# Own semaphore for the value-weight load, and a new accumulation order for the routing-rank matmuls in a fused gated cross-attention and top-1 MoE kernel

A Trainium2 kernel in raw Bass, reviewed for correctness before it was run.

## The reference

~~~python
import numpy as np
import jax
import jax.numpy as jnp
def _softmax(x, axis=-1):
    return jax.nn.softmax(x, axis=axis)
def _gelu(x):
    return jax.nn.gelu(x, approximate=True)
def _silu(x):
    return jax.nn.silu(x)
def _sigmoid(x):
    return jax.nn.sigmoid(x)
def _layernorm(x, axis=-1, eps=1e-05):
    m = jnp.mean(x, axis=axis, keepdims=True)
    v = jnp.var(x, axis=axis, keepdims=True)
    return (x - m) / jnp.sqrt(v + eps)
def _scatter_add(tgt, idx, src, axis=0):
    return tgt.at[idx].add(src)
def _segment_sum(src, seg, n):
    return jax.ops.segment_sum(src, seg, n)
kernel_name = 'mk_flamingo_gated_d1_seqx_r4_bbd7c3'
def setup_inputs(seed: int=0):
    np.random.seed(seed)
    _w = jnp.asarray
    def _rec_inputs():
        import jax
        import jax.numpy as jnp
        _rk = jax.random.key(seed)
        x = 7.22e-05 + 1 * jax.random.normal(jax.random.fold_in(_rk, 1), (8, 256, 256), jnp.float32)
        _lenS = 256 - jax.random.randint(jax.random.fold_in(_rk, 7), (8,), 0, max(1, 256 // 4) + 1, jnp.int32)
        _lenS2 = 120 - jax.random.randint(jax.random.fold_in(_rk, 8), (8,), 0, max(1, 120 // 4) + 1, jnp.int32)
        _ctx_1024P = jax.random.normal(jax.random.fold_in(_rk, 11), (8, 16, 256), jnp.float32)
        _ctx_1024c = jax.random.dirichlet(jax.random.fold_in(_rk, 511), 0.3 * jnp.ones((16,), jnp.float32), (8, 120))
        _ctx_1024t = jnp.einsum('bsk,bkd->bsd', _ctx_1024c, _ctx_1024P)
        _ctx_1024t = _ctx_1024t * jax.lax.rsqrt(jnp.mean(jnp.square(_ctx_1024t)) + 1e-12) * 0.953939
        ctx_1024 = -1.52775e-05 + 0.999936 * (_ctx_1024t + 0.3 * jax.random.normal(jax.random.fold_in(_rk, 611), (8, 120, 256), jnp.float32))
        _g = jax.random.normal(jax.random.fold_in(_rk, 9001), (2, 1), jnp.float32)
        _g = jnp.sign(_g) * jnp.maximum(jnp.abs(_g), 1.0) + (_g == 0) * 1.0
        g_xattn = _g[0]
        g_ffn = _g[1]
        return (x, ctx_1024, g_xattn, g_ffn)
    x, ctx_1024, g_xattn, g_ffn = _rec_inputs()
    def _L0_xattn_setup():
        import jax, jax.numpy as jnp
        import numpy as np
        HIDDEN = 256
        key = jax.random.key(seed)
        ks = jax.random.split(key, 8)
        s = 1.0 / np.sqrt(HIDDEN)
        return {'query': jax.random.normal(ks[0], (8, 256, HIDDEN), dtype=jnp.float32), 'ref': jax.random.normal(ks[1], (8, 1024, HIDDEN), dtype=jnp.float32), 'Wq': jax.random.normal(ks[2], (HIDDEN, HIDDEN), dtype=jnp.float32) * s, 'bq': jax.random.normal(ks[3], (HIDDEN,), dtype=jnp.float32) * s, 'Wk': jax.random.normal(ks[4], (HIDDEN, HIDDEN), dtype=jnp.float32) * s, 'bk': jax.random.normal(ks[5], (HIDDEN,), dtype=jnp.float32) * s, 'Wv': jax.random.normal(ks[6], (HIDDEN, HIDDEN), dtype=jnp.float32) * s, 'bv': jax.random.normal(ks[7], (HIDDEN,), dtype=jnp.float32) * s}
    _L0_xattn_all = _L0_xattn_setup()
    _L0_xattn_in = {k: v for k, v in _L0_xattn_all.items() if k in ('Wq', 'bq', 'Wk', 'bk', 'Wv', 'bv')}
    del _L0_xattn_all
    def _L0_ffn_setup():
        import jax, jax.numpy as jnp
        import numpy as np
        S, B, H, I, E = (128, 2, 256, 704, 8)
        key = jax.random.key(seed)
        ks = jax.random.split(key, 5)
        return {'hidden_states': jax.random.normal(ks[0], (S, B, H), dtype=jnp.float32), 'router_w': jax.random.normal(ks[1], (E, H), dtype=jnp.float32) * 0.02, 'gate_w': jax.random.normal(ks[2], (E, I, H), dtype=jnp.float32) * 0.02, 'up_w': jax.random.normal(ks[3], (E, I, H), dtype=jnp.float32) * 0.02, 'down_w': jax.random.normal(ks[4], (E, H, I), dtype=jnp.float32) * 0.02}
    _L0_ffn_all = _L0_ffn_setup()
    _L0_ffn_in = {k: v for k, v in _L0_ffn_all.items() if k in ('router_w', 'gate_w', 'up_w', 'down_w')}
    del _L0_ffn_all
    return {'x': x, 'ctx_1024': ctx_1024, 'g_xattn': g_xattn, 'g_ffn': g_ffn, 'L0_xattn_Wq': _L0_xattn_in['Wq'], 'L0_xattn_bq': _L0_xattn_in['bq'], 'L0_xattn_Wk': _L0_xattn_in['Wk'], 'L0_xattn_bk': _L0_xattn_in['bk'], 'L0_xattn_Wv': _L0_xattn_in['Wv'], 'L0_xattn_bv': _L0_xattn_in['bv'], 'L0_ffn_router_w': _L0_ffn_in['router_w'], 'L0_ffn_gate_w': _L0_ffn_in['gate_w'], 'L0_ffn_up_w': _L0_ffn_in['up_w'], 'L0_ffn_down_w': _L0_ffn_in['down_w']}
def reference(x, ctx_1024, g_xattn, g_ffn, L0_xattn_Wq, L0_xattn_bq, L0_xattn_Wk, L0_xattn_bk, L0_xattn_Wv, L0_xattn_bv, L0_ffn_router_w, L0_ffn_gate_w, L0_ffn_up_w, L0_ffn_down_w):
    import jax
    import jax.numpy as jnp
    def _L0_xattn_ref(query, ref, Wq, bq, Wk, bk, Wv, bv):
        import jax, jax.numpy as jnp
        import numpy as np
        HIDDEN = 256
        norm_fact = 1.0 / np.sqrt(HIDDEN).astype(np.float32)
        Q = query @ Wq + bq
        K = ref @ Wk + bk
        V = ref @ Wv + bv
        scores = jnp.einsum('bqh,bkh->bqk', Q, K)
        attn = jax.nn.softmax(scores, axis=-1) * norm_fact
        return jnp.einsum('bqk,bkh->bqh', attn, V)
    def _L0_ffn_ref(hidden_states, router_w, gate_w, up_w, down_w):
        import jax, jax.numpy as jnp
        import numpy as np
        S, B, H, I, E = (128, 2, 256, 704, 8)
        router_logits = jnp.einsum('sbh,eh->sbe', hidden_states, router_w)
        routing_indices = jnp.argmax(router_logits, axis=-1)
        out = jnp.zeros_like(hidden_states)
        for e in range(E):
            mask = (routing_indices == e)[..., None]
            xe = jnp.where(mask, hidden_states, 0.0)
            g = jnp.einsum('sbh,ih->sbi', xe, gate_w[e])
            u = jnp.einsum('sbh,ih->sbi', xe, up_w[e])
            ye = jnp.einsum('sbi,hi->sbh', jax.nn.silu(g) * u, down_w[e])
            out = out + jnp.where(mask, ye, 0.0)
        return out
    x = x + jnp.tanh(g_xattn[0]) * _L0_xattn_ref(_layernorm(x, axis=-1), ctx_1024, L0_xattn_Wq, L0_xattn_bq, L0_xattn_Wk, L0_xattn_bk, L0_xattn_Wv, L0_xattn_bv)
    x = x + jnp.tanh(g_ffn[0]) * _L0_ffn_ref(_layernorm(x, axis=-1), L0_ffn_router_w, L0_ffn_gate_w, L0_ffn_up_w, L0_ffn_down_w)
    return x
_drawn_inputs = setup_inputs
def setup_inputs(seed=0):
    import zlib
    import numpy as np
    out = dict(_drawn_inputs(seed))
    spreads = {}
    factors = {'L0_xattn_bq': 7.236, 'L0_xattn_bk': 8.0, 'L0_xattn_bv': 8.0}
    for name, (base, spread) in spreads.items():
        noise = np.random.default_rng([zlib.crc32(name.encode()), seed]).standard_normal(out[name].shape)
        drawn = base * np.exp(spread * noise) if base else spread * noise
        out[name] = jnp.asarray(drawn.astype(out[name].dtype))
    for name, factor in factors.items():
        out[name] = (out[name] * factor).astype(out[name].dtype)
    return out
~~~

## The kernel before

This version failed with a semaphore race:

~~~text
SemaphoreRace: PE (I-857) waits for semaphore $109 d_ctx >= 16, which can be met by SP (I-54) (incremented it to 16) and also by SP (I-57) (incremented it to 32): on hardware the wait may pass after either.
~~~

~~~python
from contextlib import ExitStack
import concourse.bass as bass
from concourse import mybir
F32 = mybir.dt.float32
BF16 = mybir.dt.bfloat16
I32 = mybir.dt.int32
U32 = mybir.dt.uint32
ALU = mybir.AluOpType
ACT = mybir.ActivationFunctionType
AX_X = mybir.AxisListType.X
P = 128
B, S, H = 8, 256, 256
K = 120
N = B * S
E, I = 8, 704
C = H // P
TB = S // P
NTOK = N // P
NT = (N + E - 1 + E * (P - 1)) // P
HALF = I // 2
CI = (I + P - 1) // P
LAST = I - (CI - 1) * P
RING = 4
EPS = 1e-5
MAGIC = 0x5F3759DF
NORM = H ** -0.5
def flamingo_moe(nc, x, ctxT, g_x, g_f, WqT, WkT, Wv, bv, WrT, Wgu, Wd, WdL, out):
    with ExitStack() as stack:
        def sb(name, shape, dt=F32):
            return stack.enter_context(nc.sbuf_tensor(name, shape, dt))
        def sem(name):
            return stack.enter_context(nc.semaphore(name))
        rows = nc.dram_tensor("x1_rows", (N + 1, H), F32, kind="Internal").ap()
        wgu = sb("wgu", [P, E, C, 4, HALF])
        wd = sb("wd", [P, E, CI, H])
        ctx_sb = sb("ctx_sb", [P, C, B * K])
        wqT = sb("wqT", [P, C, H + 1])
        wkT = sb("wkT", [P, C, H + 1])
        wv = sb("wv", [P, C, H])
        wrT = sb("wrT", [P, C, E])
        bvb = sb("bvb", [P, H])
        gates = sb("gates", [P, 2])
        tg = sb("tg", [P, 2])
        tgn = sb("tgn", [P, 1])
        bvt = bvb
        wrc = sb("wrc", [P, C, E])
        mean_w = sb("mean_w", [P, P])
        ident = sb("ident", [P, P])
        ones_row = sb("ones_row", [1, P])
        tri = sb("tri", [P, P], BF16)
        ones_b = sb("ones_b", [P, P], BF16)
        iota_p = sb("iota_p", [P, 1])
        iota_lo = sb("iota_lo", [P, P], BF16)
        iota_hi = sb("iota_hi", [P, 1, NT])
        iota_t = sb("iota_t", [P, NTOK, 1])
        iota_e = sb("iota_e", [P, 1, E])
        starts = sb("starts", [P, NT, 1])
        zrow = sb("zrow", [1, H])
        MT = sb("MT", [P, C, H + 1])
        wqbk = sb("wqbk", [P, C + 1])
        A = sb("A", [P, C, B * K])
        brow = sb("brow", [P, B * K])
        V = sb("V", [P, B, H])
        xin = sb("xin", [P, NTOK, H])
        st1 = sb("st1", [P, NTOK, 6])
        mv1 = sb("mv1", [P, NTOK, 2])
        rs1 = sb("rs1", [P, NTOK])
        nm1 = sb("nm1", [P, NTOK])
        nwt = sb("nwt", [P, 4, NTOK])
        xn = sb("xn", [P, TB, H])
        xnT = sb("xnT", [P, C, S])
        negmax = sb("negmax", [P, NTOK])
        ssum = sb("ssum", [P, NTOK])
        rsum = sb("rsum", [P, NTOK])
        prob = sb("prob", [P, TB, K])
        pT = sb("pT", [K, S])
        x1 = sb("x1", [P, 2, TB, H])
        st2 = sb("st2", [P, NTOK, 6])
        mv2 = sb("mv2", [P, NTOK, 2])
        rs2 = sb("rs2", [P, 2, NTOK])
        x1T = wkT[:, :, 0:H]
        top8 = sb("top8", [P, NTOK, 8])
        idx8 = sb("idx8", [P, NTOK, 8], U32)
        pick = sb("pick", [P, NTOK])
        oh = sb("oh", [P, NTOK, E], BF16)
        cnt = sb("cnt", [P, 5, E])
        cnt_i = sb("cnt_i", [P, 2, E], I32)
        slot = sb("slot", [P, NTOK])
        slot_i = sb("slot_i", [P, 3, NTOK], I32)
        slot_f = sb("slot_f", [P, 2, NTOK])
        tabf = sb("tabf", [P, NT])
        stat = sb("stat", [P, 2, NT])
        tab2 = sb("tab2", [P, NT])
        table = sb("table", [P, NT], I32)
        exf = sb("exf", [P, NT])
        expert = sb("expert", [P, NT], I32)
        free_x = xin[:].rearrange("p t h -> p (t h)")
        free_a = A[:].rearrange("p c n -> p (c n)")
        def part(room, start, *dims):
            size = 1
            for d in dims:
                size *= d
            names = " ".join("abc"[:len(dims)])
            view = room[:, start:start + size]
            if len(dims) > 1:
                view = view.rearrange(f"p ({names}) -> p {names}", **dict(zip("abc", dims)))
            return view, start + size
        free_c = ctx_sb[:].rearrange("p c n -> p (c n)")
        ohhi, at = part(free_c, 0, NTOK, NT)
        ohlo, _ = part(free_c[:, at:at + NTOK * P // 2].bitcast(BF16), 0, NTOK, P)
        at += NTOK * P // 2
        uv, _ = part(free_c[:, at:at + NTOK * NT].bitcast(BF16), 0, NTOK, 2, NT)
        ohlo_f, _ = part(V[:].rearrange("p b h -> p (b h)"), 0, NTOK, P)
        rsel, _ = part(brow[:], 0, NTOK, 2 * NT)
        free_q = wqT[:].rearrange("p c n -> p (c n)")
        past, at = part(free_q, 0, NT, E)
        rk, at = part(free_q, at, NTOK, E)
        xg, at = part(free_x, 0, RING, H)
        og, at = part(free_x, at, RING, H)
        xh, at = part(free_x, at, 2, H)
        xhT, at = part(free_x, at, 2, C, P)
        sg, at = part(free_x, at, I)
        hm, at = part(free_a, 0, I)
        hT, at = part(free_a, at, CI, P)
        ps = stack.enter_context(nc.psum_tensor("ps", [P, 8, 512], F32))
        d_x = [sem(f"d_x{i}") for i in range(B)]
        d_wq, d_ctx, d_sm, d_g = sem("d_wq"), sem("d_ctx"), sem("d_sm"), sem("d_g")
        d_w = [sem(f"d_w{e}") for e in range(E)]
        w_ready = sem("w_ready")
        k_pool = sem("k_pool")
        a_tg, v_tg = sem("a_tg"), sem("v_tg")
        t_mt, a_mt = sem("t_mt"), sem("a_mt")
        t_v, v_v = sem("t_v"), sem("v_v")
        t_a, a_a = sem("t_a"), sem("a_a")
        t_br, a_br = sem("t_br"), sem("a_br")
        v_chain = sem("v_chain")
        v_st1 = sem("v_st1")
        a_xn, t_t1, a_xnT = sem("a_xn"), sem("t_t1"), sem("a_xnT")
        t_s, v_max, a_exp = sem("t_s"), sem("v_max"), sem("a_exp")
        t_t2, a_pT, t_pv = sem("t_t2"), sem("a_pT"), sem("t_pv")
        v_x1, v_aggr = sem("v_x1"), sem("v_aggr")
        d_row = [sem("d_row0"), sem("d_row1")]
        d_zrow = sem("d_zrow")
        t_t3, a_x1T = sem("t_t3"), sem("a_x1T")
        t_wr, v_wrc = sem("t_wr"), sem("v_wrc")
        a_lo, v_rsel, t_stat, v_stat = sem("a_lo"), sem("v_rsel"), sem("t_stat"), sem("v_stat")
        v_sort = sem("v_sort")
        t_lg, v_oh = sem("t_lg"), sem("v_oh")
        t_rk, v_lo, t_tab, v_tab, v_exp = sem("t_rk"), sem("v_lo"), sem("t_tab"), sem("v_tab"), sem("v_exp")
        d_gath = [sem(f"d_gath{r}") for r in range(RING)]
        d_scat = [sem(f"d_scat{r}") for r in range(RING)]
        a_xh, t_tx, a_xhT = sem("a_xh"), sem("t_tx"), sem("a_xhT")
        t_gu, a_sg, v_h = sem("t_gu"), sem("a_sg"), sem("v_h")
        t_th, a_hT, v_hT = sem("t_th"), sem("a_hT"), sem("v_hT")
        t_y, v_out = sem("t_y"), sem("v_out")
        idle = {n: sem(f"idle_{n}") for n in ("pe", "act", "dve", "pool", "sp")}
        def after(eng, name, s, value):
            if isinstance(value, int):
                if value > 0:
                    eng.wait_ge(s, value)
            else:
                eng.wait_ge(s, value)
                eng.sem_inc(idle[name], 1)
        block = stack.enter_context(nc.Block())
        @block.sync
        def _(sp):
            def ap(t, c):
                return t.rearrange("(c p) n -> p c n", c=c)
            sp.dma_start(wkT[:], ap(WkT, C)).then_inc(d_wq, 16)
            sp.dma_start(wqT[:], ap(WqT, C)).then_inc(d_wq, 16)
            sp.dma_start(ctx_sb[:], ap(ctxT, C)).then_inc(d_ctx, 16)
            xv = x.rearrange("b (t p) h -> b p t h", p=P)
            for b in range(B):
                if b == 2:
                    sp.dma_start(wv[:], ap(Wv, C)).then_inc(d_ctx, 16)
                sp.dma_start(xin[:, TB * b:TB * b + TB, :], xv[b]).then_inc(d_x[b], 16)
            for e in range(E):
                sp.dma_start(wgu[:, e].rearrange("p c g n -> p (c g n)"), Wgu[e]).then_inc(d_w[e], 16)
                sp.dma_start(wd[:, e, 0:CI - 1, :].rearrange("p c n -> p (c n)"), Wd[e]).then_inc(d_w[e], 16)
                sp.dma_start(wd[0:LAST, e, CI - 1, :], WdL[e]).then_inc(d_w[e], 16)
            sp.wait_ge(k_pool, 1)
            sp.dma_start(rows[N:N + 1, :], zrow[:]).then_inc(d_zrow, 16)
            rv = rows[0:N].rearrange("(b t p) h -> b p t h", p=P, t=TB)
            for i in range(B):
                sp.wait_ge(v_x1, i + 1)
                sp.dma_start(rv[i], x1[:, i % 2]).then_inc(d_row[i % 2], 16)
            for e in range(E):
                sp.wait_ge(d_w[e], 48)
                sp.sem_inc(w_ready, 1)
        @block.gpsimd
        def _(pool):
            kinds = [
                lambda: pool.memset(zrow[:], 0.0),
                lambda: pool.memset(ident[:], 0.0),
                lambda: pool.memset(tri[:], 1.0),
                lambda: pool.memset(ones_b[:], 1.0),
                lambda: pool.memset(ones_row[:], 1.0),
                lambda: pool.memset(mean_w[:], 1.0 / H),
            ]
            for make in kinds:
                make().then_inc(k_pool, 1)
            fl = dict(allow_small_or_imprecise_dtypes=True)
            pool.wait_ge(k_pool, 6)
            pool.affine_select(out=ident[:], in_=ident[:], compare_op=ALU.not_equal, fill=1.0, base=0,
                               pattern=[[-1, P]], channel_multiplier=1).then_inc(k_pool, 1)
            pool.affine_select(out=tri[:], in_=tri[:], compare_op=ALU.is_gt, fill=0.0, base=0,
                               pattern=[[1, P]], channel_multiplier=-1).then_inc(k_pool, 1)
            pool.iota(iota_p[:], pattern=[[0, 1]], base=0, channel_multiplier=1, **fl).then_inc(k_pool, 1)
            pool.iota(iota_lo[:], pattern=[[1, P]], base=0, channel_multiplier=0, **fl).then_inc(k_pool, 1)
            pool.iota(iota_e[:].rearrange("p a b -> p (a b)"), pattern=[[1, E]], base=0, channel_multiplier=0, **fl).then_inc(k_pool, 1)
            pool.iota(iota_hi[:].rearrange("p a b -> p (a b)"), pattern=[[1, NT]], base=0, channel_multiplier=0, **fl).then_inc(k_pool, 1)
            pool.iota(iota_t[:].rearrange("p a b -> p (a b)"), pattern=[[1, NTOK]], base=-NTOK, channel_multiplier=0, **fl).then_inc(k_pool, 1)
            pool.iota(starts[:].rearrange("p a b -> p (a b)"), pattern=[[P, NT]], base=0, channel_multiplier=0, **fl).then_inc(k_pool, 1)
            for par in range(2):
                pool.wait_ge(d_row[par], 16 * (B // 2))
            pool.wait_ge(d_zrow, 16)
            pool.wait_ge(v_tab, 1)
            idx = table
            def gather(j):
                pool.indirect_dma_start(
                    out=xg[:, j % RING, :], out_offset=None, in_=rows,
                    in_offset=bass.IndirectOffsetOnAxis(ap=idx[:, j:j + 1], axis=0)).then_inc(d_gath[j % RING], 16)
            def scatter(j):
                pool.indirect_dma_start(
                    out=out, out_offset=bass.IndirectOffsetOnAxis(ap=idx[:, j:j + 1], axis=0),
                    in_=og[:, j % RING, :], in_offset=None, bounds_check=N - 1,
                    oob_is_err=False).then_inc(d_scat[j % RING], 16)
            for j in range(RING):
                gather(j)
            for j in range(NT):
                pool.wait_ge(v_out, j + 1)
                if j + RING < NT:
                    gather(j + RING)
                scatter(j)
            for r in range(RING):
                pool.wait_ge(d_scat[r], 16 * len(range(r, NT, RING)))
        @block.scalar
        def _(act):
            act.dma_start(gates[:, 0:1], g_x.to_broadcast([P, 1])).then_inc(d_g, 16)
            act.dma_start(gates[:, 1:2], g_f.to_broadcast([P, 1])).then_inc(d_g, 16)
            act.dma_start(bvb[:], bv.to_broadcast([P, H])).then_inc(d_sm, 16)
            act.dma_start(wrT[:], WrT.rearrange("(c p) n -> p c n", c=C)).then_inc(d_sm, 16)
            act.wait_ge(d_g, 32)
            act.activation(tg[:], gates[:], ACT.Tanh).then_inc(a_tg, 1)
            act.wait_ge(t_mt, 1)
            for m in range(C):
                act.activation(MT[:, m, :], ps[:, 4 + m, 0:H + 1], ACT.Copy).then_inc(a_mt, 1)
            act.activation(wqbk[:, 0:C], ps[:, 4, 300:300 + C], ACT.Copy, scale=-1.0).then_inc(a_mt, 1)
            act.activation(wqbk[0:1, C:C + 1], ps[0:1, 5, 300:301], ACT.Copy, scale=-1.0).then_inc(a_mt, 1)
            def norm1(i):
                act.wait_ge(v_st1, 1 if i < 2 else 2)
                if i:
                    act.wait_ge(t_t1, i)
                for k in range(TB):
                    t = TB * i + k
                    ins = act.activation(xn[:, k, :], xin[:, t, :], ACT.Identity,
                                         scale=rs1[:, t:t + 1], bias=nm1[:, t:t + 1])
                ins.then_inc(a_xn, 1)
            def turned1(i):
                act.wait_ge(t_t1, i + 1)
                if i:
                    act.wait_ge(t_s, i)
                act.activation(xnT[:].rearrange("p c s -> p (c s)"), ps[:, 0, :], ACT.Copy).then_inc(a_xnT, 1)
            def exps(i):
                act.wait_ge(v_max, i + 1)
                if i:
                    act.wait_ge(t_t2, i)
                for k in range(TB):
                    t = TB * i + k
                    ins = act.activation(prob[:, k, :], ps[:, 2, K * k:K * k + K], ACT.Exp, scale=-1.0,
                                         bias=negmax[:, t:t + 1], accum_out=ssum[:, t:t + 1])
                ins.then_inc(a_exp, 1)
            def turned2(i):
                act.wait_ge(t_t2, i + 1)
                if i:
                    act.wait_ge(t_pv, i)
                act.activation(pT[:], ps[0:K, 3, 0:S], ACT.Copy).then_inc(a_pT, 1)
            def turned3(i):
                act.wait_ge(t_t3, i + 1)
                if i:
                    act.wait_ge(t_lg, i)
                act.activation(x1T, ps[:, 1, :].rearrange("p (c s) -> p c s", c=C), ACT.Copy).then_inc(a_x1T, 1)
            norm1(0)
            act.wait_ge(a_mt, C + 2)
            for q in range(4):
                n, m = q // 2, q % 2
                act.wait_ge(t_a, q + 1)
                act.activation(A[:, m, 480 * n:480 * n + 480], ps[:, q, 0:480], ACT.Identity, scale=-1.0,
                               bias=wqbk[:, m:m + 1]).then_inc(a_a, 1)
            for n in range(2):
                act.wait_ge(t_br, n + 1)
                act.activation(brow[0:1, 480 * n:480 * n + 480], ps[0:1, 6 + n, 0:480], ACT.Identity, scale=-1.0,
                               bias=wqbk[0:1, C:C + 1]).then_inc(a_br, 1)
            turned1(0)
            norm1(1)
            for i in range(B):
                exps(i)
                if i + 1 < B:
                    turned1(i + 1)
                if i:
                    turned3(i - 1)
                turned2(i)
                if i + 2 < B:
                    norm1(i + 2)
            turned3(B - 1)
            act.wait_ge(v_lo, 1)
            act.activation(ohlo_f, ohlo, ACT.Copy).then_inc(a_lo, 1)
            def gathered(m, q):
                j = 4 * m + 3 + q
                r = (3 + q) % RING
                after(act, "act", d_gath[r], 16 * (m + (3 + q) // RING + 1))
                after(act, "act", t_tx, j - 1)
                act.activation(xh[:, (3 + q) % 2, :], xg[:, r, 0:H], ACT.Identity,
                               scale=stat[:, 0, bass.ds(j, 1)], bias=stat[:, 1, bass.ds(j, 1)]).then_inc(a_xh, 1)
            def turned_x(m, q):
                j = 4 * m + 3 + q
                after(act, "act", t_tx, j + 1)
                after(act, "act", t_gu, 4 * (j - 1))
                act.activation(xhT[:, (3 + q) % 2].rearrange("p c t -> p (c t)"), ps[:, 7, 0:H],
                               ACT.Copy).then_inc(a_xhT, 1)
            def turned_h(m, q):
                j = 4 * m + 3 + q
                after(act, "act", t_th, j + 1)
                after(act, "act", t_y, j)
                act.activation(hT[:, 0:4, :].rearrange("p c t -> p (c t)"), ps[:, 4, :], ACT.Copy).then_inc(a_hT, 1)
            def silus(m, q):
                j = 4 * m + 3 + q
                for half in range(2):
                    after(act, "act", t_gu, 4 * j + 2 * half + 1)
                    after(act, "act", v_h, 2 * (j - 1) + half + 1)
                    act.activation(sg[:, HALF * half:HALF * half + HALF], ps[:, 2 * half, 0:HALF],
                                   ACT.Silu).then_inc(a_sg, 1)
            def tile(m, q, first=False, ahead1=True, ahead2=True):
                if not first:
                    turned_h(m, q - 1)
                if ahead1:
                    turned_x(m, q + 1)
                if ahead2:
                    gathered(m, q + 2)
                silus(m, q)
            act.wait_ge(v_stat, 1)
            gathered(-1, 1)
            turned_x(-1, 1)
            gathered(-1, 2)
            for j in range(3):
                tile(-1, j + 1, first=(j == 0))
            for q in range(4):
                tile(0, q)
            with act.Fori(1, NT // 4 - 1, 1) as m:
                for q in range(4):
                    tile(m, q)
            m = NT // 4 - 1
            for q in range(4):
                tile(m, q, ahead1=(4 * m + 3 + q + 1 < NT), ahead2=(4 * m + 3 + q + 2 < NT))
            turned_h(m, 3)
        @block.tensor
        def _(pe):
            pe.wait_ge(d_wq, 32)
            for m in range(C):
                for c in range(C):
                    pe.matmul(ps[:, 4 + m, 0:H + 1], wkT[:, c, P * m:P * m + P], wqT[:, c, :],
                              start=(c == 0), stop=(c == C - 1))
            for m in range(C):
                for c in range(C):
                    pe.matmul(ps[:, 4, 300 + m:301 + m], wqT[:, c, P * m:P * m + P], wkT[:, c, H:H + 1],
                              start=(c == 0), stop=(c == C - 1))
            for c in range(C):
                last = pe.matmul(ps[0:1, 5, 300:301], wqT[:, c, H:H + 1], wkT[:, c, H:H + 1],
                                 start=(c == 0), stop=(c == C - 1))
            last.then_inc(t_mt, 1)
            pe.wait_ge(d_ctx, 16)
            pe.wait_ge(a_mt, C + 2)
            for q in range(4):
                n, m = q // 2, q % 2
                for c in range(C):
                    last = pe.matmul(ps[:, q, 0:480], MT[:, c, P * m:P * m + P], ctx_sb[:, c, 480 * n:480 * n + 480],
                                     start=(c == 0), stop=(c == C - 1))
                last.then_inc(t_a, 1)
            for n in range(2):
                for c in range(C):
                    last = pe.matmul(ps[0:1, 6 + n, 0:480], MT[:, c, H:H + 1], ctx_sb[:, c, 480 * n:480 * n + 480],
                                     start=(c == 0), stop=(c == C - 1))
                last.then_inc(t_br, 1)
            pe.wait_ge(k_pool, 14)
            pe.wait_ge(d_sm, 32)
            for c in range(C):
                last = pe.matmul(ps[:, 5, 0:E], mean_w[:], wrT[:, c, :], start=(c == 0), stop=(c == C - 1))
            last.then_inc(t_wr, 1)
            def turn1(i):
                pe.wait_ge(a_xn, i + 1)
                if i:
                    pe.wait_ge(a_xnT, i)
                for k in range(TB):
                    for c in range(C):
                        last = pe.transpose(ps[:, 0, S * c + P * k:S * c + P * k + P],
                                            xn[:, k, P * c:P * c + P], ident[:])
                last.then_inc(t_t1, 1)
            def context(i):
                if i:
                    pe.wait_ge(v_v, i)
                for c in range(C):
                    last = pe.matmul(ps[0:K, 6, 0:H], ctx_sb[:, c, K * i:K * i + K], wv[:, c, :],
                                     start=(c == 0), stop=(c == C - 1))
                last.then_inc(t_v, 1)
            def scores(i):
                pe.wait_ge(a_xnT, i + 1)
                if i:
                    pe.wait_ge(a_exp, i)
                for k in range(TB):
                    for c in range(C):
                        pe.matmul(ps[:, 2, K * k:K * k + K], xnT[:, c, P * k:P * k + P],
                                  A[:, c, K * i:K * i + K], start=(c == 0), stop=False)
                    last = pe.matmul(ps[:, 2, K * k:K * k + K], ones_row[:], brow[0:1, K * i:K * i + K],
                                     start=False, stop=True)
                last.then_inc(t_s, 1)
            def turn2(i):
                pe.wait_ge(a_exp, i + 1)
                if i:
                    pe.wait_ge(a_pT, i)
                for k in range(TB):
                    last = pe.transpose(ps[0:K, 3, P * k:P * k + P], prob[:, k, :], ident[:])
                last.then_inc(t_t2, 1)
            def values(i):
                pe.wait_ge(a_pT, i + 1)
                pe.wait_ge(v_v, i + 1)
                if i:
                    pe.wait_ge(v_x1, i)
                for k in range(TB):
                    last = pe.matmul(ps[:, 4, H * k:H * k + H], pT[:, P * k:P * k + P], V[0:K, i, :],
                                     start=True, stop=True)
                last.then_inc(t_pv, 1)
            def turn3(i):
                pe.wait_ge(v_x1, i + 1)
                if i:
                    pe.wait_ge(a_x1T, i)
                for k in range(TB):
                    for c in range(C):
                        last = pe.transpose(ps[:, 1, S * c + P * k:S * c + P * k + P],
                                            x1[:, i % 2, k, P * c:P * c + P], ident[:])
                last.then_inc(t_t3, 1)
            def logits(i):
                pe.wait_ge(a_x1T, i + 1)
                pe.wait_ge(v_wrc, 1)
                if i:
                    pe.wait_ge(v_oh, i)
                for k in range(TB):
                    for c in range(C):
                        last = pe.matmul(ps[:, 5, E * k:E * k + E], x1T[:, c, P * k:P * k + P], wrc[:, c, :],
                                         start=(c == 0), stop=(c == C - 1))
                last.then_inc(t_lg, 1)
            pe.wait_ge(a_a, 4)
            turn1(0)
            pe.wait_ge(a_br, 2)
            pe.wait_ge(d_ctx, 32)
            context(0)
            for i in range(B):
                scores(i)
                if i + 1 < B:
                    turn1(i + 1)
                if i:
                    turn3(i - 1)
                turn2(i)
                if i + 1 < B:
                    context(i + 1)
                values(i)
                if i:
                    logits(i - 1)
            turn3(B - 1)
            logits(B - 1)
            pe.wait_ge(v_sort, 1)
            pe.matmul(ps[:, 0, 0:NTOK * E], tri[:], oh[:].rearrange("p t e -> p (t e)"), start=True, stop=False)
            for t in range(NTOK - 1):
                pe.matmul(ps[:, 0, E * (t + 1):E * NTOK].rearrange("p (t e) -> p t e", e=E), ones_b[:],
                          oh[:, t:t + 1, :].to_broadcast([P, NTOK - 1 - t, E]), start=False, stop=(t == NTOK - 2),
                          skip_group_check=True)
            for t in range(NTOK):
                last = pe.matmul(ps[:, 1, 0:E], ones_b[:], oh[:, t, :], start=(t == 0), stop=(t == NTOK - 1))
            last.then_inc(t_rk, 1)
            pe.wait_ge(v_lo, 1)
            for t in range(NTOK):
                last = pe.matmul(ps[:, 2, 0:2 * NT], ohlo[:, t, :], uv[:, t].rearrange("p a n -> p (a n)"),
                                 start=(t == 0), stop=(t == NTOK - 1))
            last.then_inc(t_tab, 1)
            pe.wait_ge(a_lo, 1)
            pe.wait_ge(v_rsel, 1)
            for t in range(NTOK):
                last = pe.matmul(ps[:, 3, 0:2 * NT], ohlo_f[:, t, :], rsel[:, t, :], start=(t == 0), stop=(t == NTOK - 1))
            last.then_inc(t_stat, 1)
            pe.wait_ge(v_exp, 1)
            def turn_x(m, q):
                j = 4 * m + 3 + q
                after(pe, "pe", a_xh, j + 1)
                after(pe, "pe", a_xhT, j)
                for c in range(C):
                    last = pe.transpose(ps[:, 7, P * c:P * c + P], xh[:, (3 + q) % 2, P * c:P * c + P], ident[:])
                last.then_inc(t_tx, 1)
            def turn_h(m, q):
                j = 4 * m + 3 + q
                after(pe, "pe", v_h, 2 * (j + 1))
                after(pe, "pe", a_hT, j)
                after(pe, "pe", v_hT, j)
                for c in range(CI):
                    rows_ = P if c < CI - 1 else LAST
                    last = pe.transpose(ps[0:rows_, 4 + c // 4, P * (c % 4):P * (c % 4) + P],
                                        hm[:, P * c:P * c + rows_], ident[:])
                last.then_inc(t_th, 1)
            def up(m, q):
                j = 4 * m + 3 + q
                e = pe.value_load(expert[0:1, bass.ds(j, 1)], min_val=0, max_val=E - 1)
                after(pe, "pe", w_ready, e + 1)
                after(pe, "pe", a_xhT, j + 1)
                for g in range(4):
                    for c in range(C):
                        last = pe.matmul(ps[:, g, 0:HALF], xhT[:, (3 + q) % 2, c, :],
                                         wgu[:, bass.ds(e, 1), c, g, :].rearrange("p o n -> p (o n)"),
                                         start=(c == 0), stop=(c == C - 1))
                    last.then_inc(t_gu, 1)
            def down(m, q):
                j = 4 * m + 3 + q
                e = pe.value_load(expert[0:1, bass.ds(j, 1)], min_val=0, max_val=E - 1)
                after(pe, "pe", a_hT, j + 1)
                after(pe, "pe", v_hT, j + 1)
                after(pe, "pe", v_out, j)
                for c in range(CI):
                    rows_ = P if c < CI - 1 else LAST
                    last = pe.matmul(ps[:, 6, 0:H], hT[0:rows_, c, :],
                                     wd[0:rows_, bass.ds(e, 1), c, :].rearrange("p o n -> p (o n)"),
                                     start=(c == 0), stop=(c == CI - 1))
                last.then_inc(t_y, 1)
            def tile(m, q, first=False, ahead=True):
                if not first:
                    turn_h(m, q - 1)
                if ahead:
                    turn_x(m, q + 1)
                up(m, q)
                if not first:
                    down(m, q - 1)
            turn_x(-1, 1)
            for j in range(3):
                tile(-1, j + 1, first=(j == 0))
            for q in range(4):
                tile(0, q)
            with pe.Fori(1, NT // 4 - 1, 1) as m:
                for q in range(4):
                    tile(m, q)
            m = NT // 4 - 1
            for q in range(4):
                tile(m, q, ahead=(4 * m + 3 + q + 1 < NT))
            turn_h(m, 3)
            down(m, 3)
        @block.vector
        def _(dve):
            chained = [0]
            def link(ins):
                chained[0] += 1
                ins.then_inc(v_chain, 1)
                dve.wait_ge(v_chain, chained[0])
            def newton(chain, var, mean, rs, nm, n):
                ve, y, a = nwt[:, 0, 0:n], nwt[:, 1, 0:n], nwt[:, 2, 0:n]
                chain(dve.tensor_scalar(ve, var, EPS, None, ALU.add))
                chain(dve.tensor_scalar(nwt[:, 3, 0:n].bitcast(I32), ve.bitcast(I32), 1, None, ALU.logical_shift_right))
                chain(dve.tensor_scalar(y.bitcast(I32), nwt[:, 3, 0:n].bitcast(I32), -1.0, float(MAGIC), ALU.mult, ALU.add))
                for step in range(3):
                    chain(dve.tensor_tensor(a, y, y, ALU.mult))
                    chain(dve.tensor_tensor(a, a, ve, ALU.mult))
                    chain(dve.tensor_scalar(a, a, -0.5, 1.5, ALU.mult, ALU.add))
                    chain(dve.tensor_tensor(rs if step == 2 else y, a, y, ALU.mult))
                return dve.scalar_tensor_tensor(out=nm, in0=mean, scalar=-1.0, in1=rs, op0=ALU.mult, op1=ALU.mult)
            for lo, hi in ((0, 2), (2, B)):
                for b in range(lo, hi):
                    dve.wait_ge(d_x[b], 16)
                    for k in range(TB):
                        ins = dve.bn_stats(st1[:, TB * b + k, :], xin[:, TB * b + k, :])
                link(ins)
                t = slice(TB * lo, TB * hi)
                for n in range(TB * lo, TB * hi):
                    ins = dve.bn_aggr(mv1[:, n, :], st1[:, n, :])
                link(ins)
                newton(link, mv1[:, t, 1], mv1[:, t, 0], rs1[:, t], nm1[:, t], TB * (hi - lo)).then_inc(v_st1, 1)
                if lo == 0:
                    dve.wait_ge(a_tg, 1)
                    link(dve.tensor_scalar(tgn[:], tg[:, 0:1], NORM, None, ALU.mult))
                    dve.wait_ge(d_sm, 32)
                    link(dve.tensor_scalar(bvt[:], bvb[:], tgn[:, 0:1], None, ALU.mult))
            dve.wait_ge(t_wr, 1)
            for c in range(C):
                ins = dve.tensor_tensor(wrc[:, c, :], wrT[:, c, :], ps[:, 5, 0:E], ALU.subtract)
            ins.then_inc(v_wrc, 1)
            def context(i):
                dve.wait_ge(t_v, i + 1)
                dve.scalar_tensor_tensor(out=V[0:K, i, :], in0=ps[0:K, 6, 0:H], scalar=tgn[0:K, 0:1], in1=bvt[0:K, :],
                                         op0=ALU.mult, op1=ALU.add).then_inc(v_v, 1)
            def minima(i):
                dve.wait_ge(t_s, i + 1)
                dve.tensor_reduce(negmax[:, TB * i:TB * i + TB], ps[:, 2, 0:TB * K].rearrange("p (t k) -> p t k", k=K),
                                  AX_X, ALU.min).then_inc(v_max, 1)
            def residual(i):
                dve.wait_ge(a_exp, i + 1)
                link(dve.reciprocal(rsum[:, TB * i:TB * i + TB], ssum[:, TB * i:TB * i + TB]))
                dve.wait_ge(t_pv, i + 1)
                if i >= 2:
                    dve.wait_ge(d_row[i % 2], 16 * (i // 2))
                    dve.wait_ge(t_t3, i - 1)
                for k in range(TB):
                    t = TB * i + k
                    ins = dve.scalar_tensor_tensor(out=x1[:, i % 2, k, :], in0=ps[:, 4, H * k:H * k + H],
                                                   scalar=rsum[:, t:t + 1], in1=xin[:, t, :],
                                                   op0=ALU.mult, op1=ALU.add)
                ins.then_inc(v_x1, 1)
            def statistics(i):
                dve.wait_ge(v_x1, i + 1)
                for k in range(TB):
                    ins = dve.bn_stats(st2[:, TB * i + k, :], x1[:, i % 2, k, :])
                link(ins)
                for k in range(TB):
                    ins = dve.bn_aggr(mv2[:, TB * i + k, :], st2[:, TB * i + k, :])
                ins.then_inc(v_aggr, 1)
            def route(i):
                dve.wait_ge(t_lg, i + 1)
                for k in range(TB):
                    ins = dve.max(top8[:, TB * i + k, :], ps[:, 5, E * k:E * k + E])
                link(ins)
                for k in range(TB):
                    ins = dve.max_index(idx8[:, TB * i + k, :], top8[:, TB * i + k, :], ps[:, 5, E * k:E * k + E])
                ins.then_inc(v_oh, 1)
            dve.wait_ge(k_pool, 14)
            context(0)
            for i in range(B):
                if i:
                    residual(i - 1)
                minima(i)
                if i:
                    statistics(i - 1)
                if i + 1 < B:
                    context(i + 1)
                if i:
                    route(i - 1)
            residual(B - 1)
            statistics(B - 1)
            route(B - 1)
            dve.wait_ge(v_oh, B)
            link(dve.tensor_copy(pick[:], idx8[:, :, 0]))
            dve.tensor_tensor(oh[:], iota_e[:].to_broadcast([P, NTOK, E]), pick[:].unsqueeze(2).to_broadcast([P, NTOK, E]),
                              ALU.is_equal).then_inc(v_sort, 1)
            dve.wait_ge(v_aggr, B)
            newton(link, mv2[:, :, 1], mv2[:, :, 0], rs2[:, 0, :], rs2[:, 1, :], NTOK).then_inc(v_aggr, 1)
            dve.wait_ge(v_sort, 1)
            dve.wait_ge(t_rk, 1)
            n_of, padded, ends, offs = cnt[:, 0, :], cnt[:, 1, :], cnt[:, 2, :], cnt[:, 3, :]
            link(dve.tensor_scalar(n_of, ps[:, 1, 0:E], 1.0, float(P - 1), ALU.max, ALU.add))
            link(dve.tensor_copy(cnt_i[:, 0, :], n_of))
            link(dve.tensor_scalar(cnt_i[:, 1, :], cnt_i[:, 0, :], 7, 7, ALU.logical_shift_right, ALU.logical_shift_left))
            link(dve.tensor_copy(padded, cnt_i[:, 1, :]))
            link(dve.memset(cnt[:, 4, :], 0.0))
            link(dve.tensor_tensor_scan(ends, padded, cnt[:, 4, :], 0.0, ALU.add, ALU.add))
            link(dve.tensor_tensor(offs, ends, padded, ALU.subtract))
            link(dve.tensor_tensor(rk[:], ps[:, 0, 0:NTOK * E].rearrange("p (t e) -> p t e", e=E),
                                   cnt[:, 3:4, :].to_broadcast([P, NTOK, E]), ALU.add))
            link(dve.tensor_tensor(rk[:], rk[:], oh[:], ALU.mult))
            link(dve.tensor_reduce(slot[:], rk[:], AX_X, ALU.add))
            link(dve.tensor_copy(slot_i[:, 0, :], slot[:]))
            dve.tensor_scalar(slot_i[:, 1, :], slot_i[:, 0, :], P - 1, None, ALU.bitwise_and)
            link(dve.tensor_scalar(slot_i[:, 2, :], slot_i[:, 0, :], 7, None, ALU.logical_shift_right))
            link(dve.tensor_copy(slot_f[:], slot_i[:, 1:3, :]))
            for t in range(NTOK):
                dve.tensor_scalar(ohlo[:, t, :], iota_lo[:], slot_f[:, 0, t:t + 1], None, ALU.is_equal)
            link(dve.tensor_tensor(ohhi[:], iota_hi[:].to_broadcast([P, NTOK, NT]), slot_f[:, 1, :].unsqueeze(2).to_broadcast([P, NTOK, NT]), ALU.is_equal))
            dve.tensor_tensor(uv[:, :, 0, :], ohhi[:], iota_t[:].to_broadcast([P, NTOK, NT]), ALU.mult)
            dve.tensor_scalar(uv[:, :, 1, :], ohhi[:], iota_p[:, 0:1], None, ALU.mult).then_inc(v_lo, 1)
            link(dve.tensor_tensor(past[:], starts[:].to_broadcast([P, NT, E]), cnt[:, 2:3, :].to_broadcast([P, NT, E]), ALU.is_ge))
            link(dve.tensor_reduce(exf[:], past[:], AX_X, ALU.add))
            dve.tensor_scalar(expert[:], exf[:], float(E - 1), None, ALU.min).then_inc(v_exp, 1)
            dve.wait_ge(t_tab, 1)
            link(dve.tensor_scalar(tabf[:], ps[:, 2, 0:NT], float(P), float(N), ALU.mult, ALU.add))
            link(dve.tensor_tensor(tab2[:], tabf[:], ps[:, 2, NT:2 * NT], ALU.add))
            dve.tensor_copy(table[:], tab2[:]).then_inc(v_tab, 1)
            dve.wait_ge(v_aggr, B + 1)
            for n in range(2):
                ins = dve.tensor_tensor(rsel[:, :, NT * n:NT * n + NT], ohhi,
                                        rs2[:, n, :].unsqueeze(2).to_broadcast([P, NTOK, NT]), ALU.mult)
            ins.then_inc(v_rsel, 1)
            dve.wait_ge(t_stat, 1)
            dve.tensor_copy(stat[:].rearrange("p a n -> p (a n)"), ps[:, 3, 0:2 * NT]).then_inc(v_stat, 1)
            def turned_h(m, q):
                j = 4 * m + 3 + q
                after(dve, "dve", t_th, j + 1)
                after(dve, "dve", t_y, j)
                dve.tensor_copy(hT[:, 4, :], ps[:, 5, 0:P])
                dve.tensor_copy(hT[0:LAST, 5, :], ps[0:LAST, 5, P:2 * P]).then_inc(v_hT, 1)
            def gated(m, q):
                j = 4 * m + 3 + q
                for half in range(2):
                    after(dve, "dve", a_sg, 2 * j + half + 1)
                    after(dve, "dve", t_gu, 4 * j + 2 * half + 2)
                    after(dve, "dve", t_th, j)
                    n = slice(HALF * half, HALF * half + HALF)
                    dve.tensor_tensor(hm[:, n], sg[:, n], ps[:, 2 * half + 1, 0:HALF], ALU.mult).then_inc(v_h, 1)
            def finish(m, q):
                j = 4 * m + 3 + q
                r = (3 + q) % RING
                after(dve, "dve", t_y, j + 1)
                after(dve, "dve", d_scat[r], 16 * (m + (3 + q) // RING))
                dve.scalar_tensor_tensor(out=og[:, r, :], in0=ps[:, 6, 0:H], scalar=tg[:, 1:2], in1=xg[:, r, 0:H],
                                         op0=ALU.mult, op1=ALU.add).then_inc(v_out, 1)
            def tile(m, q, first=False):
                if not first:
                    turned_h(m, q - 1)
                gated(m, q)
                if not first:
                    finish(m, q - 1)
            for j in range(3):
                tile(-1, j + 1, first=(j == 0))
            for q in range(4):
                tile(0, q)
            with dve.Fori(1, NT // 4, 1) as m:
                for q in range(4):
                    tile(m, q)
            m = NT // 4 - 1
            turned_h(m, 3)
            finish(m, 3)
def kernel(x, ctx_1024, g_xattn, g_ffn, L0_xattn_Wq, L0_xattn_bq, L0_xattn_Wk, L0_xattn_bk, L0_xattn_Wv,
           L0_xattn_bv, L0_ffn_router_w, L0_ffn_gate_w, L0_ffn_up_w, L0_ffn_down_w):
    import numpy as np
    import concourse.bacc as bacc
    from concourse.bass_utils import run_bass_kernel_spmd
    def arr(a):
        return np.ascontiguousarray(a)
    gate, up, down = (np.asarray(a) for a in (L0_ffn_gate_w, L0_ffn_up_w, L0_ffn_down_w))
    gu = np.stack([gate.reshape(E, 2, HALF, C, P), up.reshape(E, 2, HALF, C, P)], axis=2)
    gu = gu.transpose(0, 5, 4, 1, 2, 3).reshape(E, P, C * 4 * HALF)
    dT = down.transpose(0, 2, 1)
    cut = (CI - 1) * P
    arrays = {
        "x": x, "ctxT": np.asarray(ctx_1024).reshape(B * K, H).T,
        "g_x": np.asarray(g_xattn).reshape(1, 1), "g_f": np.asarray(g_ffn).reshape(1, 1),
        "WqT": np.concatenate([np.asarray(L0_xattn_Wq).T, np.asarray(L0_xattn_bq).reshape(H, 1)], axis=1),
        "WkT": np.concatenate([np.asarray(L0_xattn_Wk).T, np.asarray(L0_xattn_bk).reshape(H, 1)], axis=1),
        "Wv": L0_xattn_Wv, "bv": np.asarray(L0_xattn_bv).reshape(1, H),
        "WrT": np.asarray(L0_ffn_router_w).T, "Wgu": gu,
        "Wd": dT[:, :cut].reshape(E, CI - 1, P, H).transpose(0, 2, 1, 3).reshape(E, P, (CI - 1) * H),
        "WdL": dT[:, cut:],
    }
    arrays = {f"in_{k}": arr(a) for k, a in arrays.items()}
    nc = bacc.Bacc("TRN2", target_bir_lowering=False, num_devices=1)
    args = [nc.dram_tensor(k, a.shape, mybir.dt.from_np(a.dtype), kind="ExternalInput").ap() for k, a in arrays.items()]
    out = nc.dram_tensor("out", (N, H), F32, kind="ExternalOutput").ap()
    flamingo_moe(nc, *args, out)
    r = run_bass_kernel_spmd(nc, [arrays], core_ids=[0])
    return r.results[0]["out"].reshape(B, S, H)
~~~

## The change

The kernel fuses gated cross-attention with a top-1 mixture of experts: tokens are ranked within their expert on PE, gathered 128 at a time by slot, run through the expert and scattered back. This revision gives the `wv` load a semaphore of its own, `d_wv`, so that `d_ctx` counts only the context load and each PE wait has one possible source. It also reorders the rank group in PSUM bank 0. The cross-tile `ones_b` products now open the group, and the triangular within-tile product over all 128 columns closes it.

~~~diff
--- before.py
+++ after.py
@@ -123,9 +123,9 @@
         hm, at = part(free_a, 0, I)
         hT, at = part(free_a, at, CI, P)
         ps = stack.enter_context(nc.psum_tensor("ps", [P, 8, 512], F32))
         d_x = [sem(f"d_x{i}") for i in range(B)]
-        d_wq, d_ctx, d_sm, d_g = sem("d_wq"), sem("d_ctx"), sem("d_sm"), sem("d_g")
+        d_wv, d_wq, d_ctx, d_sm, d_g = sem("d_wv"), sem("d_wq"), sem("d_ctx"), sem("d_sm"), sem("d_g")
         d_w = [sem(f"d_w{e}") for e in range(E)]
         w_ready = sem("w_ready")
         k_pool = sem("k_pool")
         a_tg, v_tg = sem("a_tg"), sem("v_tg")
@@ -171,9 +171,9 @@
             sp.dma_start(ctx_sb[:], ap(ctxT, C)).then_inc(d_ctx, 16)
             xv = x.rearrange("b (t p) h -> b p t h", p=P)
             for b in range(B):
                 if b == 2:
-                    sp.dma_start(wv[:], ap(Wv, C)).then_inc(d_ctx, 16)
+                    sp.dma_start(wv[:], ap(Wv, C)).then_inc(d_wv, 16)
                 sp.dma_start(xin[:, TB * b:TB * b + TB, :], xv[b]).then_inc(d_x[b], 16)
             for e in range(E):
                 sp.dma_start(wgu[:, e].rearrange("p c g n -> p (c g n)"), Wgu[e]).then_inc(d_w[e], 16)
                 sp.dma_start(wd[:, e, 0:CI - 1, :].rearrange("p c n -> p (c n)"), Wd[e]).then_inc(d_w[e], 16)
@@ -450,9 +450,9 @@
                 last.then_inc(t_lg, 1)
             pe.wait_ge(a_a, 4)
             turn1(0)
             pe.wait_ge(a_br, 2)
-            pe.wait_ge(d_ctx, 32)
+            pe.wait_ge(d_wv, 16)
             context(0)
             for i in range(B):
                 scores(i)
                 if i + 1 < B:
@@ -467,13 +467,14 @@
                     logits(i - 1)
             turn3(B - 1)
             logits(B - 1)
             pe.wait_ge(v_sort, 1)
-            pe.matmul(ps[:, 0, 0:NTOK * E], tri[:], oh[:].rearrange("p t e -> p (t e)"), start=True, stop=False)
             for t in range(NTOK - 1):
                 pe.matmul(ps[:, 0, E * (t + 1):E * NTOK].rearrange("p (t e) -> p t e", e=E), ones_b[:],
-                          oh[:, t:t + 1, :].to_broadcast([P, NTOK - 1 - t, E]), start=False, stop=(t == NTOK - 2),
+                          oh[:, t:t + 1, :].to_broadcast([P, NTOK - 1 - t, E]), start=(t == 0), stop=False,
                           skip_group_check=True)
+            pe.matmul(ps[:, 0, 0:NTOK * E], tri[:], oh[:].rearrange("p t e -> p (t e)"), start=False, stop=True,
+                      skip_group_check=True)
             for t in range(NTOK):
                 last = pe.matmul(ps[:, 1, 0:E], ones_b[:], oh[:, t, :], start=(t == 0), stop=(t == NTOK - 1))
             last.then_inc(t_rk, 1)
             pe.wait_ge(v_lo, 1)
~~~

## The check

The check is the build for the chip, then a run in the instruction-level simulator with its race detector on. The run must end, and the outputs must be finite and agree with the reference within bounds. The ways it can end:

A. it passes
B. a data race: two accesses to the same memory (SBUF, PSUM or DRAM) that nothing orders, a PSUM bank conflict among them
C. a semaphore race: a wait that different increments can meet, or an increment or clear that is not ordered with a wait and can change what the wait sees
D. deadlock or hang: instructions wait on each other for ever, whether the build finds the cycle, the simulator stops, or the run times out
E. NaN or inf turns up in an output or on the way
F. wrong values: finite, but they differ from the reference by more than the check allows
G. a read of memory that was never written or still holds another tile's data, or an access out of bounds
H. the build refuses the kernel: no space, an operand or instruction that the hardware rules do not allow, or a check of the builder such as low-precision accumulation
I. the chip stops the program with an error

## The review, before the run

**Rank group in bank 0 (least trust).** The opener is now the t = 0 `ones_b` matmul with `start=(t == 0)`. It writes only columns 8..127 (`E * (t + 1):E * NTOK`). The closing `tri` matmul writes columns 0..127 with `start=False`. Columns 0..7 are therefore never written by a starting matmul, and the fp32 transposes of `turn1` left their written bits set over stale xn data.

What saves it is the zero region. As the Trainium skill's PSUM page states, a first matmul clears the bits of the whole 2 KiB bank on every quadrant it writes, not only its own columns. M is 128, so all four quadrants are cleared. `tri` then finds columns 0..7 clear and overwrites them; columns 8..127 are set and it adds. No other start falls in bank 0 in between. The sum is the same as before, and 0/1 bf16 operands are exact in fp32. It would give wrong ranks only if the simulator cleared just the output footprint. `skip_group_check=True` is on every member, so the group check should not object.

**Order around bank 0.** Its last reader was `turned1(7)`, which PE has passed through `a_xnT >= 8` in `scores(7)`. DVE reads it for `rk` after `t_rk`, which sits on a later PE matmul. Safe.

**`d_ctx` / `d_wv`.** `d_ctx` has one DMA and one wait at 16. `d_wv` has one DMA, and `pe.wait_ge(d_wv, 16)` stands before `context(0)`. No wait on 32 is left. The reported race is closed.

**Other DMA semaphores.**
- `d_wq` 32, `d_sm` 32, `d_g` 32 and `d_w[e]` 48 each wait for their full total.
- `d_row[i % 2]`: `residual(i)` waits for 16*(i//2). The next store of that parity needs `v_x1 >= i + 1`, which that residual produces.
- `d_gath[r]`: ACT waits for 16*(j//4 + 1). `gather(j+4)` needs `v_out >= j + 1`, downstream of that wait.
- `d_scat[r]`: `finish(j)` waits for 16*(j//4), and `scatter(j)` follows `finish(j)`.

**Trip counts.** NT = 3071//128 = 23. PE and ACT peel j = 0..6, loop m = 1..3 (j = 7..18), then do 19..22. DVE loops m = 1..4 and ends with the tail of j = 22. The `ahead` guards stop at 23. Final counts agree: `t_gu` 92, `v_h` 46, `v_out` 23.

**Deadlock.** Stepping attention trips 0 and 1 and MoE tiles 0 and 1 through PE, ACT, DVE and Pool, every wait has a producer earlier in the cycle. `down(j-1)` after `up(j)` is matched by DVE doing `gated(j)` before `finish(j-1)`.

**PSUM reuse in the MoE.** `up(j)` rewrites banks 0–3 after `turn_h(j-1)` waited for `v_h >= 2*j`, which covers both SiLU and gate reads. For j = 0, ACT's `v_stat` wait and the gather's `v_tab` wait cover the old bank 2 and 3 readers. Banks 4/5 wait on `a_hT`/`v_hT`, bank 6 on `v_out`, bank 7 on `a_xhT`.

**Aliased SBUF.** `ctx_sb` holds 1760 of 1920 columns, `xin` 3776 of 4096, `A` 1472 of 1920, `wqT` 312 of 514, and `brow` 736 of 960. Each of these overwrites follows `t_rk` or a later signal, after the last read of what the room held.

**Padding and uninitialised reads.** Empty slots give index 2048, the zeroed row, and `stat` 0; the scatter drops them through `bounds_check=N - 1`. The last `wd` chunk is read only in its 64 loaded rows.

**Numerics.** Negated scores with a minimum give the correct softmax shift. Centring `WrT` preserves the argmax of the normalised row. Three Newton steps suffice for rsqrt. Remaining doubts are near-tied routing and overlapping scatters to distinct rows of `out`.

Chances: A 0.77, B 0.04, C 0.04, D 0.01, E 0.01, F 0.09, G 0.01, H 0.02, I 0.01.

Forecast: A.

## The result

The version passed the check.

## Why

**The context wait.** The one failure shown was in the earlier version: PE's wait for `d_ctx >= 16` could be met by two SP increments, to 16 and to 32. Both `ctx_sb` and `wv` were counted on `d_ctx`. The Trainium skill's "DMA: Bandwidth & Descriptors" page explains why that matters: a DMA's 16 arrives in parts from independent engines, so a second DMA in flight can fill a count meant for the first.

After the change `d_ctx` has one DMA and one wait at 16. The `wv` load ends in `.then_inc(d_wv, 16)`, and `pe.wait_ge(d_wv, 16)` stands before `context(0)`. Each wait now has one source, and the run reports no race. Changing only the increment and leaving `pe.wait_ge(d_ctx, 32)` would have left PE waiting for a count that never comes (not run).

**Shared DMA semaphores that remain.** `d_wq`, `d_sm`, `d_g` and `d_w[e]` are waited on only at their full totals of 32, 32, 32 and 48. The ring semaphores do have partial waits, but the next DMA on the same semaphore cannot be issued until the wait has passed. `residual(i)` waits on `d_row[i % 2]` for `16 * (i // 2)`, and the next store of that parity needs the `v_x1` which that residual raises. The gathers and scatters are closed in the same way through `v_out`.

**The rank group in bank 0.** There are 15 `ones_b` matmuls in this group. The first, with `start=(t == 0)`, writes columns 8..127. The last `tri` matmul writes 0..127 with `start=False, stop=True`. For columns 8..127 the bits are set, so `tri` adds the within-tile rank to the counts of earlier tiles. Columns 0..7 belong to token tile 0, which has no earlier tiles, so they must be overwritten.

That needs their written bits clear when `tri` arrives. The opener clears them if its start clears the whole bank on the quadrants it writes, and with M = 128 those are all four. Had they stayed set, the ranks of tile 0 would have been added to old `xn` transposes, and the slots, the table and the gathered rows would have been wrong. The pass shows that this did not happen.

Two small slips would break it (neither run). With `start=True` on `tri`, the cross-tile counts are overwritten and tokens of different tiles share slots. With a start on every `ones_b` matmul, the t = 1 matmul clears the bits of columns 8..15, which it does not rewrite; `tri` then overwrites the count from tile 0.

**Order around bank 0.** PE passed `a_xnT >= 8` in `scores(7)`, so ACT had finished reading the bank. DVE reads the ranks after `t_rk`, which is attached to the last matmul of the later bank 1 group.

**Not settled.** The pass does not show why the rank order was changed: the earlier order starts on all 128 columns, and the only fault reported for that version is the semaphore race. It also does not show which instruction cleared columns 0..7. If each transpose carries a start of its own, the last transpose of `turn1(7)` writes columns 384..511 and had already cleared them. The margin of the numerics is not printed either.

## On a chip

The new rank order relies on a start clearing written bits beyond the columns it writes; the skill page "PSUM — Partial Sum Buffer" reports this as measured on trn2 for the 2 KiB bank and the written quadrants, and warns that a mistake there gives wrong numbers without an error. DMA timing and the accuracy of the activation tables on a chip are left open, since no chip run is shown.

## The review in hindsight

The forecast was right. The deciding step was to count columns: the opener covers 8..127, `tri` covers 0..127, and columns 0..7 are correct only if they are overwritten. The review then tied this to the bank-wide clear, and it checked that no wait at 32 on `d_ctx` remained.

One step is stated more firmly than the code allows: the fp32 transposes of `turn1` "left their written bits set over stale xn data". The start flag of `pe.transpose` is not printed. `turn1` writes columns 0..127, 256..383, 128..255 and 384..511 in that order, so if each transpose starts a group, only the last range keeps its bits. Columns 0..7 would then be clear before the rank group begins. The conclusion holds either way, but the claimed danger from set bits was assumed.

## What to carry to other kernels

When a wait on a DMA semaphore is below the total that may already have been issued on it, give each load its own semaphore or order the next issue after the wait, and move the waits together with the increments. When an accumulation group is reordered, list for each column which matmul writes it first and whether its written bit is clear at that moment. A start that covers fewer columns than the group leans on trn2's bank-wide clear for the other columns, unless those hold zeros. Check that a start has covered every quadrant the group writes, and that no later start falls in that bank and those quadrants before the group ends.
